# A change to a kernel

A Trainium2 kernel in Tile. Each change is traced through the code before it is run; then its result is given, and at the end why.

## The inputs

From the reference program:

~~~python
kernel_name = 'mk_gnn_resnorm_d1_gnn_r8_859a8e'
_drawn_inputs = setup_inputs
def setup_inputs(seed: int=0):
    np.random.seed(seed)
    _w = jnp.asarray
    def _rec_inputs():
        import jax
        import jax.numpy as jnp
        _gk = jax.random.key(seed)
        x = -0.0003713 + 1 * jax.random.normal(jax.random.fold_in(_gk, 1), (12500, 128), jnp.float32)
        src = jax.random.randint(jax.random.fold_in(_gk, 2), (200000,), 0, 12500, jnp.int32)
        dst = jax.random.randint(jax.random.fold_in(_gk, 3), (200000,), 0, 12500, jnp.int32)
        _o = jnp.argsort(dst, stable=True)
        src = src[_o]
        dst = dst[_o]
        edge_type_8 = jax.random.randint(jax.random.fold_in(_gk, 12), (200000,), 0, 8, jnp.int32)
        return (x, src, dst, edge_type_8)
    x, src, dst, edge_type_8 = _rec_inputs()
    def _L0_gnn_setup():
        import jax, jax.numpy as jnp
        import numpy as np
        N_NODES = 12500
        N_EDGES = 200000
        HIDDEN = 128
        N_REL = 8
        N_BASES = 8
        N_LAYERS = 2
        def _rgcn_conv(x, src, dst, et, basis, comp, root, bias):
            W = jnp.einsum('rb,bio->rio', comp, basis)
            xw = jnp.einsum('ni,rio->nro', x, W)
            msgs = xw[src, et]
            seg = dst * N_REL + et
            summed = jax.ops.segment_sum(msgs, seg, num_segments=N_NODES * N_REL)
            cnt = jax.ops.segment_sum(jnp.ones((msgs.shape[0],), x.dtype), seg, num_segments=N_NODES * N_REL)
            mean = summed / jnp.maximum(cnt, 1.0)[:, None]
            agg = mean.reshape(N_NODES, N_REL, HIDDEN).sum(axis=1)
            return agg + x @ root + bias
        key = jax.random.key(seed)
        ks = jax.random.split(key, 8)
        x = jax.random.normal(ks[0], (N_NODES, HIDDEN), dtype=jnp.float32)
        edge_index = jax.random.randint(ks[1], (2, N_EDGES), 0, N_NODES, dtype=jnp.int64)
        edge_type = jax.random.randint(ks[2], (N_EDGES,), 0, N_REL, dtype=jnp.int64)
        s = 1.0 / np.sqrt(HIDDEN)
        basis = jax.random.normal(ks[3], (N_LAYERS, N_BASES, HIDDEN, HIDDEN), dtype=jnp.float32) * s
        comp = jax.random.normal(ks[4], (N_LAYERS, N_REL, N_BASES), dtype=jnp.float32) * (1.0 / np.sqrt(N_BASES))
        root = jax.random.normal(ks[5], (N_LAYERS, HIDDEN, HIDDEN), dtype=jnp.float32) * s
        bias = jnp.zeros((N_LAYERS, HIDDEN), dtype=jnp.float32)
        return {'x': x, 'edge_index': edge_index, 'edge_type': edge_type, 'basis': basis, 'comp': comp, 'root': root, 'bias': bias}
    _L0_gnn_all = _L0_gnn_setup()
    _L0_gnn_in = {k: v for k, v in _L0_gnn_all.items() if k in ('basis', 'comp', 'root', 'bias')}
    del _L0_gnn_all
    return {'x': x, 'src': src, 'dst': dst, 'edge_type_8': edge_type_8, 'L0_gnn_basis': _L0_gnn_in['basis'], 'L0_gnn_comp': _L0_gnn_in['comp'], 'L0_gnn_root': _L0_gnn_in['root'], 'L0_gnn_bias': _L0_gnn_in['bias']}
def setup_inputs(seed=0):
    import zlib
    import numpy as np
    out = dict(_drawn_inputs(seed))
    spreads = {'L0_gnn_bias': (0.0, 0.1)}
    factors = {}
    for name, (base, spread) in spreads.items():
        noise = np.random.default_rng([zlib.crc32(name.encode()), seed]).standard_normal(out[name].shape)
        drawn = base * np.exp(spread * noise) if base else spread * noise
        out[name] = jnp.asarray(drawn.astype(out[name].dtype))
    for name, factor in factors.items():
        out[name] = (out[name] * factor).astype(out[name].dtype)
    return out
~~~

## The kernel

This version passes the check below. Parts that the changes do not touch are left out, as marked.

~~~python
from contextlib import ExitStack
import concourse.bass as bass
import concourse.tile as tile
from concourse import mybir
from concourse.masks import make_identity
from concourse._compat import with_exitstack
F32 = mybir.dt.float32
F16 = mybir.dt.float16
I32 = mybir.dt.int32
BF16 = mybir.dt.bfloat16
AF = mybir.ActivationFunctionType
ALU = mybir.AluOpType
AX = mybir.AxisListType
PSUM = bass.MemoryType.PSUM
DRAM = bass.MemoryType.DRAM
P_MAX = 128
@with_exitstack
def general_path(
    ctx: ExitStack,
    tc: tile.TileContext,
    x: bass.AP,
    src: bass.AP,
# ... lines 23 to 29 left out
):
    nc = tc.nc
    P = 128
    N, D = x.shape
    E = src.shape[0]
    L, NB = basis.shape[0], basis.shape[1]
    R = comp.shape[1]
    NT = (N + P - 1) // P
    G = 4
    NACC = 2
    T = -(-E // (P * G)) * G
    NG = T // G
    FULL = E // T
    TAIL = E - FULL * T
    ROWS = NT * P * R
    SPARE = N * R + R
    assert SPARE + P <= ROWS and D == P and FULL == P - 1 and R * NT <= 1024
    const = ctx.enter_context(tc.tile_pool(name="g_const", bufs=1))
    dram = ctx.enter_context(tc.tile_pool(name="g_dram", bufs=1, space=DRAM))
    src_i = const.tile([P, T], I32, name="src_i")
    key_f = const.tile([P, T], F32, name="key_f")
    lo_h = const.tile([P, T], F16, name="lo_h")
    hk_f = const.tile([P, T], F32, name="hk_f")
    pad0 = 96
    with tc.tile_pool(name="g_edges", bufs=1) as ep:
        dst_i = ep.tile([P, T], I32, name="dst_i")
        et_i = ep.tile([P, T], I32, name="et_i")
        for dst_t, a, fill in ((src_i, src, 0), (dst_i, dst, N), (et_i, et, 0)):
            nc.vector.memset(dst_t[pad0:P, TAIL:], fill)
            for p0, p1 in ((0, 112), (112, FULL)):
                nc.sync.dma_start(dst_t[p0:p1, :], a[p0 * T:p1 * T].rearrange("(p t) -> p t", t=T))
            nc.sync.dma_start(dst_t[FULL:P, :TAIL], a[FULL * T:E].rearrange("(p t) -> p t", p=1))
        ia = ep.tile([P, T], I32, name="ia")
        fa = ep.tile([P, T], F32, name="fa")
        etf = ep.tile([P, T], F32, name="etf")
# ... lines 65 to 69 left out
        ib = ep.tile([P, T], I32, name="ib")
        fb = ep.tile([P, T], F32, name="fb")
# ... lines 72 to 74 left out
    ident = const.tile([P, P], F32, name="ident")
    make_identity(nc, ident)
    jmp = const.tile([P, P], I32, name="jmp")
    nc.gpsimd.iota(jmp, pattern=[[1, P]], base=0, channel_multiplier=-1)
    earlier = const.tile([P, P], F32, name="earlier")
    nc.vector.tensor_scalar(earlier, jmp, 0.0, None, op0=ALU.is_lt)
    lo_io = const.tile([P, P], F16, name="lo_io")
    nc.gpsimd.iota(lo_io, pattern=[[1, P]], base=0, channel_multiplier=0,
                   allow_small_or_imprecise_dtypes=True)
    hk_io = const.tile([P, NT * R], F16, name="hk_io")
    nc.gpsimd.iota(hk_io, pattern=[[1, NT * R]], base=0, channel_multiplier=0,
                   allow_small_or_imprecise_dtypes=True)
    spare = const.tile([P, 1], F32, name="spare")
    nc.gpsimd.iota(spare, pattern=[[0, 1]], base=SPARE, channel_multiplier=1,
                   allow_small_or_imprecise_dtypes=True)
    eps = const.tile([P, 1], F32, name="eps")
    nc.vector.memset(eps, 1e-5)
    FREE = ROWS * D // P
    ZC = FREE // 14
    accs = [[dram.tile([ROWS, D], F32, name=f"acc{l}_{i}") for i in range(NACC)] for l in range(L)]
    h1_d = dram.tile([N, D], F32, name="h1_d")
    def zero(l, zeros):
        for c in range(FREE // ZC):
            for i in range(NACC):
                flat = accs[l][i].rearrange("(p k) f -> p (k f)", p=P)
                nc.sync.dma_start(flat[:, c * ZC:(c + 1) * ZC], zeros)
    w_sb = const.tile([P, L, R + 1, D], F32, name="w_sb")
    bias_sb = const.tile([P, L, D], F32, name="bias_sb")
    x_sb = const.tile([P, NT, D], F32, name="x_sb")
    h1_sb = const.tile([P, NT, D], F32, name="h1_sb")
    inv = const.tile([P, NT * R], F32, name="inv")
    idx = const.tile([P, T], I32, name="idx")
    def weights():
        with tc.tile_pool(name="g_wload", bufs=1) as wp:
            comp_sb = wp.tile([P, L * R * NB], F32, name="comp_sb")
# ... lines 110 to 113 left out
            for l in range(L):
                b_sb = wp.tile([P, NB, D], F32, name="b_sb")
# ... lines 116 to 125 left out
        NF = N // P
# ... lines 127 to 131 left out
    def edges(l, table, cnt):
        AHEAD = 3
        with ExitStack() as es:
            gp = es.enter_context(tc.tile_pool(name=f"g_gp{l}", bufs=AHEAD + 2))
            wk = es.enter_context(tc.tile_pool(name=f"g_wk{l}", bufs=2))
            pk_p = es.enter_context(tc.tile_pool(name=f"g_pk{l}", bufs=3, space=PSUM))
            pa_p = es.enter_context(tc.tile_pool(name=f"g_pa{l}", bufs=3, space=PSUM))
            rows = {}
            def gather(g):
                rows[g] = gp.tile([P, G, D], F32, name="rows")
                for j in range(G):
                    t = g * G + j
                    nc.gpsimd.indirect_dma_start(
                        out=rows[g][:, j, :], out_offset=None, in_=table,
                        in_offset=bass.IndirectOffsetOnAxis(ap=src_i[:, t:t + 1], axis=0))
            for g in range(min(AHEAD, NG)):
                gather(g)
            for g in range(NG):
                ts = slice(g * G, (g + 1) * G)
                pk = pk_p.tile([P, G, P], F32, name="pk")
# ... lines 152 to 154 left out
                same = wk.tile([P, G, P], F32, name="same", bufs=3)
                nc.vector.tensor_tensor(same, pk, key_f[:, ts].unsqueeze(2).to_broadcast([P, G, P]),
                                        op=ALU.is_equal)
                if l == 0:
                    dup = wk.tile([P, G, P], F32, name="dup")
                    nc.vector.tensor_tensor(dup, same, earlier[:, None, :].to_broadcast([P, G, P]),
                                            op=ALU.mult)
                    n_dup = wk.tile([P, G], F32, name="n_dup")
                    nc.vector.tensor_reduce(n_dup, dup, axis=AX.X, op=ALU.max)
                    off = wk.tile([P, G], F32, name="off")
# ... lines 165 to 167 left out
                    lo1 = wk.tile([P, G, P], F16, name="lo1")
# ... lines 169 to 171 left out
                    hk1 = wk.tile([P, G, NT * R], F16, name="hk1")
# ... lines 173 to 182 left out
                pa = pa_p.tile([P, G, D], F32, name="pa")
                for j in range(G):
                    nc.tensor.matmul(pa[:, j, :], same[:, j, :], xg[:, j, :], start=True, stop=True)
                sums = gp.tile([P, G, D], F32, name="sums")
# ... lines 187 to 189 left out
                for j in range(G):
                    t = g * G + j
                    nc.gpsimd.indirect_dma_start(
                        out=accs[l][t % NACC],
                        out_offset=bass.IndirectOffsetOnAxis(ap=idx[:, t:t + 1], axis=0),
                        in_=sums[:, j, :], in_offset=None, compute_op=ALU.add)
    def nodes(l, h_sb):
        last = l == L - 1
        with ExitStack() as es:
            sp = es.enter_context(tc.tile_pool(name=f"g_sp{l}", bufs=2))
            wk = es.enter_context(tc.tile_pool(name=f"g_nw{l}", bufs=2))
            pt_p = es.enter_context(tc.tile_pool(name=f"g_pt{l}", bufs=2, space=PSUM))
            po_p = es.enter_context(tc.tile_pool(name=f"g_po{l}", bufs=2, space=PSUM))
            for nt in range(NT):
# ... lines 204 to 206 left out
                for i in range(NACC):
                    si = sp.tile([P, R * D], F32, name=f"s{i}")
# ... lines 209 to 211 left out
                diag = wk.tile([P, R, P], F32, name="diag")
# ... lines 213 to 215 left out
                mT = wk.tile([P, R + 1, P], F32, name="mT")
                for r0 in range(0, R + 1, 4):
                    r1 = min(r0 + 4, R + 1)
                    pt = pt_p.tile([P, 4, P], F32, name=f"pt{r0}", bufs=2)
# ... lines 220 to 227 left out
                po = po_p.tile([P, D], F32, name="po")
                for r in range(R + 1):
                    nc.tensor.matmul(po[:n], mT[:, r, :n], w_sb[:, l, r, :], start=(r == 0), stop=(r == R))
                y = wk.tile([P, D], F32, name="y")
                nc.vector.tensor_add(y[:n], po[:n], bias_sb[:n, l, :])
                h_new = wk.tile([P, D], F32, name="h_new") if last else h1_sb[:, nt, :]
# ... lines 234 to 238 left out
                v = wk.tile([P, D], F32, name="v")
                nc.vector.tensor_add(v[:n], h_new[:n], x_sb[:n, nt, :])
                st = wk.tile([P, nc.vector.BN_STATS_DIM], F32, name="st")
                nc.vector.bn_stats(st[:n], v[:n])
                mv = wk.tile([P, nc.vector.BN_AGGR_DIM], F32, name="mv")
                nc.vector.bn_aggr(mv[:n], st[:n])
                rs = wk.tile([P, 1], F32, name="rs")
                nc.scalar.activation(rs[:n], mv[:n, 1:2], AF.Sqrt, bias=eps[:n])
                nc.vector.reciprocal(rs[:n], rs[:n])
                o = wk.tile([P, D], F32, name="o")
                nc.vector.tensor_scalar(o[:n], v[:n], mv[:n, 0:1], rs[:n], op0=ALU.subtract, op1=ALU.mult)
                nc.scalar.dma_start(out[n0:n0 + n, :], o[:n])
    with tc.tile_pool(name="g_cntp", bufs=1, space=PSUM) as cp:
        cnt = cp.tile([P, 2, 512], F32, name="cnt")
        with tc.tile_pool(name="g_zp", bufs=1) as zp:
            zeros = zp.tile([P, ZC], F32, name="zeros")
# ... lines 255 to 266 left out
class Plan:
    def __init__(self, tc, lanes):
        nc = tc.nc
        self.engines = {"PE": nc.tensor, "ACT": nc.scalar, "DVE": nc.vector, "POOL": nc.gpsimd, "SP": nc.sync}
        self.sems = {e: tc.alloc_semaphore(f"s_{e}") for e in self.engines}
        self.lanes = {}
        for kind, n in lanes.items():
            for i in range(n):
                self.sems[kind, i] = tc.alloc_semaphore(f"s_{kind}{i}")
# ... lines 276 to 282 left out
    def mark(self, eng):
        self.signals[eng].add(self.count[eng])
# ... lines 285 to 287 left out
        def need(d, op):
            proc, at = self.ops[op][0:2]
            d[proc] = max(d.get(proc, 0), at)
# ... lines 291 to 360 left out
    def landed(self, stores):
        for p in self.last:
            if (p[0] in ("hw", "aq")) == stores:
                self.engines["SP"].wait_ge(self.sems[p], self.count[p])
class Ring:
    def __init__(self, pool, n, shape, dtype, name):
        self.name, self.at = name, 0
        self.tiles = n if pool is None else [pool.tile(shape, dtype, name=f"{name}{i}") for i in range(n)]
    def take(self):
        i = self.at
        self.at = (i + 1) % len(self.tiles)
        return self.tiles[i], (self.name, i)
# ... lines 373 to 386 left out
):
    nc = tc.nc
    P = 128
    N, D = x.shape
    E = src.shape[0]
    L, NB = basis.shape[0], basis.shape[1]
    R = comp.shape[1]
    NT = (N + P - 1) // P
    K = P // R
    T = -(-E // P)
    LAST = E - (T - 1) * P
    B = -(-T // P)
    BF = T // P
    TL = T - BF * P
    Q = 8
    NQ = -(-T // Q)
    G = 8
    NG = -(-T // G)
    GB = P // G
    HALO = 48
    C = P + 2 * HALO
    W = P + HALO
    S4 = 4
    AHEAD = 5
    CLOSE = 2
    LATE = 6
    H = R // 2
    S = 8
    GN = P * S
    NX = -(-N // GN)
    HA = 24
    FIRST = 10
    TABLE = 50
    SOLO = 50
    FLAG = 100
    SOON = 16
    LAG = 3
    DONE = NT - 4
    FULL = NQ - 4
    assert D == P and R * K == P and B == BF + 1 and 1 < TL and LAST < P and BF % 4 == 0 and Q == G and N % 2 == 0
    assert FULL == NQ - 4
    main = slice(HALO, HALO + P)
    const = ctx.enter_context(tc.tile_pool(name="const", bufs=1))
    dram = ctx.enter_context(tc.tile_pool(name="dram", bufs=1, space=DRAM))
    psum = ctx.enter_context(tc.tile_pool(name="psum", bufs=1, space=PSUM))
    def keep(shape, dtype, name):
        return const.tile(shape, dtype, name=name)
    y_d = dram.tile([N * R, D], F32, name="y_d")
    w_d = dram.tile([L, R * D, D], F32, name="w_d")
    idx = keep([P, B * P], I32, "idx")
    idy = keep([P, B * P], I32, "idy")
    kr = keep([P, B * P], F32, "kr")
    w = keep([P, B * P], F32, "w")
    near = keep([P, B * P], F32, "near")
    pos = keep([P, B, 2 * R], F32, "pos")
    w_sb = keep([P, L, R + 1, D], F32, "w_sb")
    bias_t = keep([P, L], F32, "bias_t")
    eps = keep([P, 1], F32, "eps")
    ones = keep([P, 1], F32, "ones")
    ident = keep([P, P], F32, "ident")
    id_h = keep([P, P], F16, "id_h")
    jmp = keep([P, P], I32, "jmp")
    iota_f = keep([P, 2 * P], F32, "iota_f")
    part = keep([P, 1], I32, "part")
    over = {}
    at = HA * P
    def early(n, dtype, name, cells):
        nonlocal at
        over[name] = (at, at + n, cells)
        at += n
        return lambda arena: arena[:, over[name][0]:over[name][1]].bitcast(dtype)
    eq_f = [early(S4 * 4 * C // 2, F16, f"eq{i}", [("eq", i, s) for s in range(S4)]) for i in range(2)]
    low_f = early(4 * C, I32, "low", ["low"])
    key_f = early(4 * C // 2, F16, "key", ["key"])
    b_f = early(L * NB * D, F32, "b_sb", [("b_sb", l) for l in range(L)])
    src_f = early(B * P, I32, "src_i", [("src", b) for b in range(B)] + [("src", BF, 1), ("pad", "src")])
    tu_f = [early(4 * P, F32, f"tu{i}", [("tu", i)] + [("tu", i, b) for b in range(4)]) for i in range(3)]
    dx_f = early(B * C, I32, "dx", [("dx", b) for b in range(B)] + [("dx", 0, n) for n in (1, 2, 3)]
                 + [("dx", BF, 1), ("pad", "dx")])
    ex_f = early(B * C, I32, "ex", [("ex", b) for b in range(B)] + [("ex", 0, n) for n in (1, 2, 3)]
                 + [("ex", BF, 1), ("pad", "ex")])
    arena = keep([P, max(at, NT * P)], F32, "arena")
    hT = arena[:, :NT * P]
    dx, ex = (f(arena).rearrange("p (b c) -> p b c", b=B) for f in (dx_f, ex_f))
    src_i = src_f(arena).rearrange("p (b c) -> p b c", b=B)
    b_sb = b_f(arena).rearrange("p (l c) -> p l c", l=L)
    key = key_f(arena).rearrange("p (b c) -> p b c", b=4)
    low = low_f(arena).rearrange("p (b c) -> p b c", b=4)
    turns = Ring(None, [f(arena).rearrange("p (b c) -> p b c", b=4) for f in tu_f], None, None, "tu")
    eqs = Ring(None, [f(arena).rearrange("p (s b c) -> p s b c", s=S4, b=4) for f in eq_f], None, None, "eq")
    def h_cells(j):
        return [("h", j)] + [c for a, b, cells in over.values() if a < (j + 1) * P and b > j * P for c in cells]
    comp_sb = keep([P, L * R * NB], F32, "comp_sb")
    first = keep([P, B], F32, "first")
    mine = keep([P, GB], F32, "mine")
    base = keep([P, B, GB // 2, 2], F32, "base")
    small = {n: keep([P, 1], t, n) for n, t in (
        ("nb_i", I32), ("nb_n", F32), ("p_in", I32), ("p_inf", F32), ("p_g", I32), ("p_gf", F32),
        ("p_r", I32), ("p_rf", F32), ("p_b", I32), ("p_bf", F32))}
    pick = keep([P, NB + K], F32, "pick")
    mix = keep([P, L * R], F32, "mix")
    mixer = keep([P, L * R, K], F32, "mixer")
    sel = keep([P, G, K], F32, "sel")
    spread = keep([P, B, GB], F32, "spread")
    rows_r = Ring(const, AHEAD + 2, [P, Q, D], F32, "rows")
    dm_t = keep([P, 2, Q * 2 * P], F32, "dm")
    sT_r = Ring(const, 2, [P, R, G, K], F32, "sT")
    pl_r = Ring(const, 3, [P, 2 * P], F32, "pl")
    ys_r = Ring(const, 4, [P, D], F32, "ys")
    carry_r = Ring(const, 2, [P, P], F32, "carry")
    id_k = keep([P, P], F32, "id_k")
    id_r = keep([P, P], F32, "id_r")
    nfirst = keep([P, B], F32, "nfirst")
    yr_r = Ring(const, 2, [P, R, D], F32, "y_row")
    xg_r = Ring(const, 2, [P, S, D], F32, "x_g")
    wide_r = Ring(const, 2, [P, GN], F32, "wide")
    st_r = Ring(const, 2, [P, S, nc.vector.BN_STATS_DIM + nc.vector.BN_AGGR_DIM + 1], F32, "st")
    bank = psum.tile([P, 4 * P], I32, name="cols")
    cols = bank[:, :P].bitcast(F16)
    key_p = bank[:, P:P + 2 * W].bitcast(F16).rearrange("p (b c) -> p b c", b=4)
    s_b = [(psum.tile([P, 4, P], F32, name=f"s{i}"), ("ps", i)) for i in range(2)]
    y_full = (psum.tile([P, 4, P], F32, name="y"), ("py", 0))
    y_b = [(y_full[0][:, 0, :], y_full[1])]
    po_b = [(psum.tile([P, 4, P], F32, name=f"po{i}"), ("po", i)) for i in range(2)]
    pt_b = (psum.tile([P, 4, P], F32, name="pt"), ("pt", 0))
    ct_b = (psum.tile([P, 4, P], F32, name="ct"), ("ct", 0))
    y_b.append((ct_b[0][:, 0, :], ct_b[1]))
    fails = keep([P, B + 4], F32, "fails")
    fix = keep([P, 3], F32, "fix")
    fix_i = keep([P, 1], I32, "fix_i")
    real = keep([P, B], F32, "real")
    part_f = keep([P, 1], F32, "part_f")
    span = keep([P, B], F32, "span")
    lsp = keep([P, 2], F32, "lsp")
    off = keep([P, B], F32, "off")
    o2 = keep([P, B], F32, "o2")
    nb_f = keep([1, 1], F32, "nb_f")
    plan = Plan(tc, {"hw": 8, "aq": 4, "gq": 4})
    plan.seen, plan.last = {}, {}
    def vec(emit, reads=(), writes=()):
        plan.add("DVE", emit, reads, writes)
    def act(emit, reads=(), writes=()):
        plan.add("ACT", emit, reads, writes)
    def pe(emit, reads=(), writes=()):
        plan.add("PE", emit, reads, writes)
    def pool(emit, reads=(), writes=()):
        plan.add("POOL", emit, reads, writes)
    def load(out_t, in_t, reads=(), writes=(), q="SP"):
        e = nc.sync if q == "SP" else nc.scalar
        plan.add(q, lambda: e.dma_start(out_t, in_t), reads, writes, lane="hw" if q == "SP" else "aq")
    def copy(out_t, in_t, reads, writes):
        act(lambda: nc.scalar.activation(out_t, in_t, AF.Copy), reads, writes)
    def vcopy(out_t, in_t, reads, writes):
        vec(lambda: nc.vector.tensor_copy(out_t, in_t), reads, writes)
    def in_turn(emits):
        def emit():
            for e in emits:
                last = e()
            return last
        return emit
    rows_g = {}
    def floats(t, n):
        return t[:, n * P:(n + 1) * P]
    mixer_f = mixer.rearrange("p m k -> p (m k)")
    fix_rows, fix_dm = jmp.bitcast(F32), mixer_f
    fix_rows_c, fix_dm_c = ["jmp"], ["mixer"]
    y_done = [("y_d", j) for j in range(NT - 2)] + [("y_d", j, k) for j in (NT - 2, NT - 1) for k in (0, 1)]
    def gather(l, q):
        if q >= NQ:
            return
        t, cell = rows_r.take()
        rows_g[l, q] = (t, cell)
        ids = idx if l == 0 else idy
        b = q * Q // P
        reads = [("idy" if l else "idx", b)]
        if l == 0 and q == 0:
            reads = [("idx0", 0), ("idx0", Q // 2)]
        if l == 1 and q == 0:
            reads += y_done[:DONE]
        if l == 1 and q == SOON // Q:
            reads += y_done + ["fix_i"]
        table_t = x if l == 0 else y_d[:DONE * P * R, :] if q < SOON // Q else y_d
        fixes = l == 1 and q == SOON // Q
        def some(i0, i1):
            def emit():
                ins = []
                if fixes:
                    ins.append(nc.gpsimd.indirect_dma_start(
                        out=fix_rows, out_offset=None, in_=y_d,
                        in_offset=bass.IndirectOffsetOnAxis(ap=fix_i[:, 0:1], axis=0)))
                for i in range(i0, i1):
                    ins.append(nc.gpsimd.indirect_dma_start(
                        out=t[:, i - q * Q, :], out_offset=None, in_=table_t,
                        in_offset=bass.IndirectOffsetOnAxis(ap=ids[:, i:i + 1], axis=0)))
                return ins
            return emit
        i0, n = q * Q, in_quad(q)
        after = [("done", l)] if q >= NQ - LATE else []
        if q == NQ - 2:
            for h in range(2):
                plan.add("POOL", some(i0 + h * 4, i0 + h * 4 + 4), reads, [cell + (h,)], lane="gq", n=4, after=after)
        elif l == 1 and q == NQ - 1:
            for i in range(n):
                plan.add("POOL", some(i0 + i, i0 + i + 1), reads, [cell + (i,)], lane="gq", n=1, after=after)
        else:
            plan.add("POOL", some(i0, i0 + n), reads,
                     [cell + (0,), cell + (1,)] + (fix_rows_c if fixes else []), lane="gq",
                     n=n + fixes, after=after)
    def gathers(l, o):
        if o + AHEAD < NQ - LATE:
            gather(l, o + AHEAD)
        elif NQ - LATE <= o + CLOSE < NQ:
            gather(l, o + CLOSE)
        return o + CLOSE == NQ - 1
    def mixers():
        for op, val, a, f in ((ALU.logical_shift_right, 4, "p_b", "p_bf"), (ALU.bitwise_and, K - 1, "p_r", "p_rf")):
            vec(lambda op=op, val=val, a=a: nc.vector.tensor_single_scalar(small[a], part, val, op=op), ["part"], [a])
            vec(lambda a=a, f=f: nc.vector.tensor_copy(small[f], small[a]), [a], [f])
        vec(lambda: nc.vector.tensor_scalar(pick[:, :NB], iota_f[:, :NB], small["p_bf"], None, op0=ALU.is_equal),
            ["iota", "p_bf"], ["pick0"])
        vec(lambda: nc.vector.tensor_scalar(pick[:, NB:NB + K], iota_f[:, :K], small["p_rf"], None, op0=ALU.is_equal),
            ["iota", "p_rf"], ["pick1"])
        c3 = comp_sb.rearrange("p (m b) -> p m b", b=NB)
        vec(lambda: nc.vector.tensor_tensor(c3, c3, pick[:, None, :NB].to_broadcast([P, L * R, NB]), op=ALU.mult),
            ["pick0"], ["comp"])
        vec(lambda: nc.vector.tensor_reduce(mix, c3, axis=AX.X, op=ALU.add), ["comp"], ["mix"])
        vec(lambda: nc.vector.tensor_tensor(mixer, mix.unsqueeze(2).to_broadcast([P, L * R, K]),
                                            pick[:, None, NB:NB + K].to_broadcast([P, L * R, K]), op=ALU.mult),
            ["mix", "pick1"], ["mixer"])
    def weights(l, banks):
        o, oc = yr_r.tiles[l], ("y_row", l)
        of = o.rearrange("p r d -> p (r d)")
        for h in range(2):
            b, bc = banks[h]
            pe(lambda b=b, h=h: nc.tensor.matmul(b.rearrange("p t d -> p (t d)"),
                                                 mixer[:, l * R:(l + 1) * R, :].rearrange("p r k -> p (r k)"),
                                                 b_sb[:, l, h * 4 * P:(h + 1) * 4 * P], start=True, stop=True),
               ["mixer", ("b_sb", l)], [bc])
            copy(of[:, h * 4 * P:(h + 1) * 4 * P], b.rearrange("p t d -> p (t d)"), [bc], [oc + (h,)])
        load(w_d[l].rearrange("(p i) o -> p (i o)", i=R), of, [oc + (0,), oc + (1,)], [("w_d", l)])
        load(w_sb[:, l, :R, :], w_d[l].rearrange("(r i) o -> i r o", r=R), [("w_d", l)], [("w", l, r) for r in range(R)])
    def rows(a, t0, n, c0, c1):
        return bass.AP(tensor=a.tensor, offset=a.offset + t0 * P + c0, ap=[[P, n], [1, c1 - c0]])
    def blocks(a, b0, b1, c0, c1):
        return bass.AP(tensor=a.tensor, offset=a.offset + b0 * P * P + c0,
                       ap=[[P, P], [P * P, b1 - b0], [1, c1 - c0]])
    groups = [(0, 1)] + [(b, min(b + 4, B)) for b in range(1, B, 4)]
    def load_ends(b0, b1):
        for q, a, t, nm in (("ACT", dst, dx, "dx"), ("SP", et, ex, "ex")):
            load(t[:, b0:min(b1, BF), :], blocks(a, b0, min(b1, BF), -HALO, P + HALO), [],
                 [(nm, b) for b in range(b0, min(b1, BF))], q)
            if b1 == B:
                load(t[:TL - 1, BF, :], rows(a, BF * P, TL - 1, -HALO, P + HALO), [("pad", nm)], [(nm, BF)], q)
                load(t[TL - 1:TL, BF, :HALO + LAST], rows(a, T - 1, 1, -HALO, LAST), [("pad", nm)],
                     [(nm, BF, 1)], q)
    def ends(nm, b0, b1):
        return [(nm, b) for b in range(b0, b1)] + ([(nm, BF, 1)] if b1 == B else [])
    def start():
        for q, t in (("SP", 0), ("ACT", Q // 2)):
            load(idx[:, t:t + Q // 2], bass.AP(tensor=src.tensor, offset=src.offset + t * P,
                                               ap=[[1, P], [P, Q // 2], [1, 1]]), [], [("idx0", t)], q)
        load(src_i[:, 0, :], rows(src, 0, P, 0, P), [], [("src", 0)], "ACT")
        pool(lambda: nc.gpsimd.iota(jmp, pattern=[[1, P]], base=0, channel_multiplier=-1), [], ["jmp"])
        pool(lambda: nc.gpsimd.iota(part, pattern=[[0, 1]], base=0, channel_multiplier=1), [], ["part"])
        pool(lambda: nc.gpsimd.iota(iota_f, pattern=[[1, 2 * P]], base=0, channel_multiplier=0,
                                    allow_small_or_imprecise_dtypes=True), [], ["iota"])
        pool(lambda: nc.gpsimd.iota(dx[:, BF, :], pattern=[[1, C]], base=N - (TL - 1) * P - HALO - LAST,
                                    channel_multiplier=P), [], [("pad", "dx")])
        vec(lambda: nc.vector.memset(dx[0:1, 0, :HALO], -1), [], [("dx", 0)])
        vec(lambda: nc.vector.memset(ex[0:1, 0, :HALO], R), [], [("ex", 0)])
        vec(lambda: nc.vector.memset(src_i[:, BF, :], 0), [], [("pad", "src")])
        vec(lambda: nc.vector.memset(ex[:, BF, :], R), [], [("pad", "ex")])
        vec(lambda: nc.vector.tensor_scalar(ident, jmp, 0.0, None, op0=ALU.is_equal), ["jmp"], ["ident"])
        for q, a, t, nm in (("ACT", dst, dx, "dx"), ("SP", et, ex, "ex")):
            load(t[0:1, 0, HALO:], rows(a, 0, 1, 0, P + HALO), [], [(nm, 0, 1)], q)
            load(t[1:113, 0, :], rows(a, 1, 112, -HALO, P + HALO), [], [(nm, 0, 2)], q)
            load(t[113:P, 0, :], rows(a, 113, P - 113, -HALO, P + HALO), [], [(nm, 0, 3)], q)
        load(src_i[:, 1:BF, :], blocks(src, 1, BF, 0, P), [], [("src", b) for b in range(1, BF)])
        load(src_i[:TL - 1, BF, :], rows(src, BF * P, TL - 1, 0, P), [("pad", "src")], [("src", BF)])
        load(src_i[TL - 1:TL, BF, :LAST], rows(src, T - 1, 1, 0, LAST), [("pad", "src")], [("src", BF, 1)])
        load(comp_sb, bass.AP(tensor=comp.tensor, offset=comp.offset, ap=[[0, P], [1, L * R * NB]]), [],
             ["comp"], "ACT")
        load(b_sb[:, 0], basis[0].rearrange("b (h i) o -> (b h) (i o)", i=R), [], [("b_sb", 0)])
        load_ends(*groups[1])
        for l in range(L):
            load(w_sb[:, l, R, :], root[l], [], [("w", l, R)], "ACT")
        for l in range(L):
            load(bias_t[:, l:l + 1], bass.AP(tensor=bias.tensor, offset=bias.offset + l * D, ap=[[1, P], [1, 1]]), [],
                 [("bias_t", l)], "ACT")
        load(b_sb[:, 1], basis[1].rearrange("b (h i) o -> (b h) (i o)", i=R), [], [("b_sb", 1)])
        for g in groups[2:]:
            load_ends(*g)
    def turned(by, dst_t, name, src_t, src_c, b0, b1, skip=0):
        pt, pc = pt_b
        nb = b1 - b0
        def emit():
            for b in range(nb):
                last = nc.tensor.transpose(pt[:, b, :], src_t[:, b, :], ident)
            return last
        pe(emit, [src_c, "ident"], [pc])
        o = dst_t[:, b0 * P + skip:b1 * P]
        i = pt[:, :nb, :].rearrange("p b t -> p (b t)")[:, skip:]
        cells = [(name, b) for b in range(b0, b1)]
        if by == "ACT":
            copy(o, i, [pc], cells)
# ... lines 692 to 696 left out
        def emit():
            for b in range(nb):
                for i, (t, _, m, _) in enumerate(parts):
                    last = nc.tensor.matmul(pt[:, b, :], t[:, b, :], m, start=(i == 0), stop=(i == len(parts) - 1))
            return last
# ... lines 702 to 709 left out
    def sources(b0, b1):
        t, c = turns.take()
        vec(lambda: nc.vector.tensor_copy(t[:, :b1 - b0, :], src_i[:, b0:b1, :]), ends("src", b0, b1), [c])
        turned("DVE", idx, "idx", t, c, b0, b1, Q if b0 == 0 else 0)
# ... lines 714 to 742 left out
            def emit(ss=ss, eq=eq, s0=s0):
                for s in ss:
                    nc.tensor.matmul(ct[:, :nb, :], id_h, eq[:, s - s0, :nb, main], start=(s == 1), stop=False)
                    last = nc.tensor.matmul(ct[:, :nb, :], id_h, eq[:, s - s0, :nb, HALO - s:HALO + P - s],
                                            start=False, stop=(s == HALO - 1))
                return last
# ... lines 749 to 779 left out
        def emit():
            for b in range(nb):
                last = nc.tensor.transpose(pt[:, b, :], nr[:, b, :], ident)
            return last
# ... lines 784 to 886 left out
        def count():
            for j in range(SOON):
                nc.tensor.matmul(pt[:, 0, j:SOON], every, f[:, :SOON - j], start=(j == 0), stop=False)
            return nc.tensor.matmul(pt[:, 0, :SOON], after_me, f, start=False, stop=True)
# ... lines 891 to 905 left out
            def collect(half=half, hots=hots):
                for i in range(Q):
                    last = nc.tensor.matmul(pt[:, 0, :3], hots[i // 4][0][:, i % 4, :], vals[:, half * Q + i, :],
                                            start=(i == 0), stop=(i == Q - 1))
                return last
# ... lines 911 to 921 left out
    def check_all():
        pt, pc = pt_b
        pb = pt.rearrange("p b t -> p (b t)")
        pe(lambda: nc.tensor.matmul(pb[0:1, :B + 4], ones, fails, start=True, stop=True),
           ["ones"] + [("fails", b) for b in range(B + 4)], [pc])
        vec(lambda: nc.vector.tensor_reduce(nb_f, pb[0:1, :B + 4], axis=AX.X, op=ALU.max), [pc], ["nb_f"])
        vec(lambda: nc.vector.tensor_copy(bad, nb_f), ["nb_f"], ["bad"])
    def rows_of(j):
        return min(P, N - j * P)
    def tiles_of(g):
        return min(G, T - g * G)
    def in_quad(q):
        return min(Q, T - q * Q)
    dms, sT, ys, pl, ym = {}, {}, {}, {}, {}
    acc, carry, vs, xs, xT, wide = {}, {}, {}, {}, {}, {}
    def slot_hots(q):
        t, c = dms2[q] = dm2_r.take()
        i0 = q * Q
        vec(in_turn([lambda i=i: nc.vector.tensor_scalar(
            t[:, i, :], cols[:, :2 * K], kr[:, i0 + i:i0 + i + 1], w[:, i0 + i:i0 + i + 1], op0=ALU.is_equal,
            op1=ALU.mult) for i in range(Q)]),
            ["cols", "rel", ("wt", q * Q // P)], new(c))
    def slot_place(q):
        o, oc = pl[q] = pl2_r.take()
        vec(lambda: nc.vector.tensor_scalar(o, cols, pos[:, q // (2 * R), q % (2 * R):q % (2 * R) + 1], None,
                                            op0=ALU.is_equal),
            ["cols", "pos"], new(oc))
    def onehot(l, q, g=None):
        if l == 1:
            for p in range(q - LAG, FULL if q == FULL + 1 else q - LAG + 1):
                if 0 <= p < FULL and p not in pl:
                    slot_place(p)
            plan.mark("DVE")
        if l == 1 and q < FULL:
            slot_hots(q)
            plan.mark("DVE")
# ... lines 958 to 995 left out
    def shape_of(n):
        m = min(GN, N - n * GN)
        return (P, S) if m == GN else (m // 2, 2)
    def in_rows(a, n):
        p, k = shape_of(n)
        return a[n * GN:n * GN + p * k, :].rearrange("(p s) d -> p (s d)", s=k)
    ends_at = [(j, rows_of(j)) for j in range((NX - 1) * S, NT)]
    assert len(ends_at) == 2
    def load_x(n):
        if n >= NX:
            return
        p, k = shape_of(n)
        t, c = xs[n] = xg_r.take()
        if n == NX - 1:
            for s, (j, p) in enumerate(ends_at):
                load(t[:p, s, :], x[j * P:j * P + p, :], [], [c])
            return
        load(t[:p, :k, :].rearrange("p s d -> p (s d)"), in_rows(x, n), [], [c])
    def by_slot(t, n):
        p, k = shape_of(n)
        return t[:, :p * k].rearrange("f (p s) -> f s p", s=k)
# ... lines 1017 to 1020 left out
        def first_step():
            t, c = xs[n]
            if h == 0:
                xT[n] = wide_r.take()
            def emit():
                for s in range(m):
                    r = ends_at[s][1] if n == NX - 1 else p
                    last = nc.tensor.transpose(pt[:, s, :r], t[:r, 4 * h + s, :], ident[:r, :r])
                return last
            pe(emit, [c, "ident"], [pc])
        def second_step(copy=copy):
            o, oc = xT[n]
            if n == NX - 1:
                for s, (_, r) in enumerate(ends_at):
                    copy(o[:, s * P:s * P + r], pt[:, s, :r], [pc], [oc + (s,)])
                return
            copy(by_slot(o, n)[:, 4 * h:4 * h + m, :], pt[:, :m, :p], [pc], [oc + (h,)])
        return first_step, second_step
    def x_cols(j):
        n = rows_of(j)
        o, oc = xT[j * P // GN]
        return o[:, j * P % GN:j * P % GN + n], [oc + (0,), oc + (1,)]
    def two_blocks(g):
        return (g + 1) // 2 - 1
# ... lines 1045 to 1048 left out
        def some(i0, i1):
            def emit():
                for i in range(i0, i1):
                    last = nc.tensor.matmul(s_b[i // 4][0][:, i % 4, :], t[:, i, :],
                                            d[:, i, :], start=True, stop=True)
                return last
            return emit
# ... lines 1056 to 1061 left out
    def take_means(o, half=None):
        n = in_quad(o)
        if o not in sT:
            sT[o] = sT_r.take()
        t, c = sT[o]
        for h in range(-(-n // 4)) if half is None else (half,):
            m = min(4, n - 4 * h)
            s, sc = s_b[h]
            copy(t[:, :, 4 * h:4 * h + m, :].rearrange("p r t k -> p t r k"),
                 s[:, :m, :].rearrange("p t (r k) -> p t r k", k=K), [sc], [c + (h,)])
    def product(g):
        nt = tiles_of(g)
        m = nt * K
        t, c = sT.pop(g)
        y, yc = ym[g] = y_b[0]
        def emit():
            for r in range(R):
                last = nc.tensor.matmul(y[:m], t[:, r, :nt, :].rearrange("p t k -> p (t k)"), w_sb[:, 0, r, :],
                                        start=(r == 0), stop=(r == R - 1))
            return last
        pe(emit, [c + (0,), c + (1,)] + [("w", 0, r) for r in range(R)], [yc])
    def take_product(g):
        m = tiles_of(g) * K
        y, yc = ym.pop(g)
        o, oc = ys[g] = ys_r.take()
        copy(o[:m], y[:m], [yc], [oc])
# ... lines 1088 to 1103 left out
        def emit():
            ins = nc.tensor.matmul(a, o[:m], t[:m], start=opens, stop=last and not root_in)
            if root_in:
                ins = nc.tensor.matmul(a[:, :rows_of(k)], w_sb[:, 0, R, :], xt, start=False, stop=last)
            return ins
# ... lines 1109 to 1145 left out
        def carry_step():
            if k + 1 < NT:
                a, ac = acc[k]
                nt, ncell = carry[k + 1] = carry_r.take()
                vec(lambda: nc.vector.tensor_scalar(nt, a[:, P:], bias_t[:, l:l + 1], None, op0=ALU.add),
                    [ac, ("bias_t", l)], [ncell])
# ... lines 1152 to 1158 left out
            def first_step():
                pe(lambda: nc.tensor.matmul(hb[:n].rearrange("p r d -> p (r d)"), hT[:, j * P:j * P + n],
                                            w_sb[:, 1, k * H:(k + 1) * H, :].rearrange("p r d -> p (r d)"),
                                            start=True, stop=True),
                   [("h", j)] + [("w", 1, r) for r in range(k * H, (k + 1) * H)], [bc])
            def second_step(copy=copy):
                if split and k == 1:
                    vec(lambda: nc.vector.tensor_copy(yr[:n, H:, :], hb[:n]), [bc], [yrc + (k,)])
                else:
                    copy(yr[:n, k * H:(k + 1) * H, :], hb[:n], [bc], [yrc + (k,)])
                if split:
                    load(y_d[j * P * R:(j * P + n) * R, :].rearrange("(p r) d -> p r d", r=R)[:, k * H:(k + 1) * H, :],
                         yr[:n, k * H:(k + 1) * H, :], [yrc + (k,)], [("y_d", j, k)])
                elif k == 1:
                    stores.append(lambda: load(
                        y_d[j * P * R:(j * P + n) * R, :].rearrange("(p r) d -> p (r d)", r=R),
                        yr[:n].rearrange("p r d -> p (r d)"), [yrc + (0,), yrc + (1,)], [("y_d", j)], "ACT"))
# ... lines 1176 to 1192 left out
    def home(where, n, *cell):
        a = taken[where]
        taken[where] += n
        assert taken[where] <= homes[where].shape[1], where
        old[cell] = homes_c[where]
        return homes[where][:, a:a + n], cell
# ... lines 1199 to 1212 left out
    def new(cell):
        if cell in touched:
            return [cell]
        touched.add(cell)
        return [cell] + old[cell]
    hb = {}
    def open_block(k):
        n = rows_of(k)
        t, c = hb_b[k % 4]
        copy(t[:, :n], hT[:, k * P:k * P + n], [("h", k)], new(c))
        plan.mark("ACT")
        hb[k] = t, c
    def slot_numbers():
        ki = idx
        cells = [("kr", b) for b in range(B)]
        ic = homes_c["idx"]
        vec(lambda: nc.vector.tensor_copy(ki, kr), cells, ic)
        vec(lambda: nc.vector.tensor_single_scalar(ki, ki, K - 1, op=ALU.bitwise_and), [], ic)
        vec(lambda: nc.vector.tensor_copy(kr, ki), ic, cells + ["rel"])
        odd = kr.rearrange("p (t b) -> p t b", b=2)[:, :, 1]
        vec(lambda: nc.vector.tensor_scalar(odd, odd, float(K), None, op0=ALU.add), cells, ["rel"])
        plan.mark("DVE")
# ... lines 1235 to 1238 left out
        def emit():
            for i in range(Q):
                last = nc.tensor.matmul(m0[i // 2 * 2 * K:(i // 2 + 1) * 2 * K, :], d[:, i, :], t[:, i, :],
                                        start=i % 2 == 0, stop=i % 2 == 1)
            return last
# ... lines 1244 to 1263 left out
        def emit():
            ins = nc.tensor.matmul(a, o[:m], t[:m], start=opens, stop=last and not root_in and not fixed)
            if fixed:
                ins = nc.tensor.matmul(a, fix_rows, fix_dm, start=False, stop=last and not root_in)
            if root_in:
                ins = nc.tensor.matmul(a[:, :rows_of(k)], w_sb[:, 1, R, :], ht[:, :rows_of(k)], start=False, stop=last)
            return ins
# ... lines 1271 to 1282 left out
        def some(i0, i1):
            def emit():
                for i in range(i0, i1):
                    ins = nc.tensor.matmul(a, t[:, i, :], d[:, i, :],
                                           start=(opens and i == 0), stop=(last and i == n - 1))
                    if i == 0 and root_in:
                        nc.tensor.matmul(a[:, :rows_of(k)], w_sb[:, 1, R, :], ht, start=False, stop=False)
                return ins
            return emit
# ... lines 1292 to 1308 left out
    def first_sums():
        xt, xc = xs[NX - 1]
        for i, ((_, p), (b, bc)) in enumerate(zip(ends_at, po_b)):
            pe(lambda i=i, p=p, b=b: nc.tensor.matmul(b[:p, 0, :], ident[:p, :p], xt[:p, i, :], start=True, stop=False),
               [xc, "ident"], [bc])
        k = NT - 1
        a, ac = acc[k] = acc_b[k % 2]
        m = rows_of(k)
        ht, hc = hb[k]
        pe(lambda: nc.tensor.matmul(a[:, :m], w_sb[:, 1, R, :], ht[:, :m], start=True, stop=False),
           [hc, ("w", 1, R)], [ac])
    def last_norm(i):
# ... lines 1321 to 1326 left out
        A, M = nc.vector.BN_STATS_DIM, nc.vector.BN_AGGR_DIM
        t = st[:p, i, :]
        def turn():
            pe(lambda: nc.tensor.matmul(y, vt[:, i * P:i * P + p], ident, start=False, stop=True),
               [vc + (j,), "ident"], [bc])
        def stats():
            vec(lambda: nc.vector.bn_stats(t[:, :A], y), [bc], [sc + (i, 0)])
            vec(lambda: nc.vector.bn_aggr(t[:, A:A + M], t[:, :A]), [sc + (i, 0)], [sc + (i, 1)])
            act(lambda: nc.scalar.activation(t[:, A + M:], t[:, A + 1:A + 2], AF.Sqrt, bias=eps[:p]),
                [sc + (i, 1), "eps"], [sc + (i, 2)])
        def one_by():
            vec(lambda: nc.vector.reciprocal(t[:, A + M:], t[:, A + M:]), [sc + (i, 2)], [sc + (i, 3)])
        def scale():
            vec(lambda: nc.vector.tensor_scalar(z, y, t[:, A:A + 1], t[:, A + M:], op0=ALU.subtract, op1=ALU.mult),
                [sc + (i, 1), sc + (i, 3), bc, xc], [xc + (i,)])
            load(out[j * P:j * P + p, :], z, [xc + (i,)], [("out", NX - 1, i)], ("SP", "ACT")[i])
        return turn, stats, one_by, scale
    def norm(n):
# ... lines 1345 to 1348 left out
        A, M = nc.vector.BN_STATS_DIM, nc.vector.BN_AGGR_DIM
        z = xt[:p]
        halves = [(h, min(4, k - 4 * h)) for h in range(-(-k // 4))]
        def turn(h, m):
            b, bc = po_b[h]
            def emit():
                for s in range(m):
                    last = nc.tensor.transpose(b[:p, s, :], by_slot(vt, n)[:, 4 * h + s, :], ident)
                return last
            pe(emit, [vc + (j,) for j in range(n * S, min(n * S + S, NT))] + ["ident"], [bc])
            plan.mark("PE")
        def add(h, m):
            b, bc = po_b[h]
            zh = z[:, 4 * h:4 * h + m, :]
            vec(lambda: nc.vector.tensor_add(zh, b[:p, :m, :], zh), [bc, xc], [xc + (0,)])
            plan.mark("DVE")
        def each(f):
            return in_turn([lambda s=s: f(s) for s in range(k)])
        def stats():
            vec(each(lambda s: nc.vector.bn_stats(st[:p, s, :A], z[:, s, :])), [xc + (0,)], [sc + (0,)])
        def aggr():
            vec(each(lambda s: nc.vector.bn_aggr(st[:p, s, A:A + M], st[:p, s, :A])), [sc + (0,)], [sc + (1,)])
        def root_of():
            act(lambda: nc.scalar.activation(st[:p, :k, A + M], st[:p, :k, A + 1], AF.Sqrt, bias=eps[:p]),
                [sc + (1,), "eps"], [sc + (2,)])
        def one_by():
            vec(lambda: nc.vector.reciprocal(st[:p, :k, A + M], st[:p, :k, A + M]), [sc + (2,)], [sc + (3,)])
        def scale():
            vec(each(lambda s: nc.vector.tensor_scalar(z[:, s, :], z[:, s, :], st[:p, s, A:A + 1], st[:p, s, A + M:],
                                                       op0=ALU.subtract, op1=ALU.mult)),
                [sc + (1,), sc + (3,)], [xc + (0,)])
        def store():
            cut = p // 16 * 16
            for q, p0, p1 in (("SP", 0, cut), ("ACT", cut, p)):
                if p1 > p0:
                    load(in_rows(out, n)[p0:p1], xt[p0:p1, :k, :].rearrange("p s d -> p (s d)"), [xc + (0,)],
                         [("out", n, q)] + ([xc] if p0 == 0 else []), q)
# ... lines 1386 to 1389 left out
    def sup(q):
        return (q * Q + G) // (2 * G) - 1
    def load_flag():
        engines = {"PE": mybir.EngineType.PE, "ACT": mybir.EngineType.Activation, "DVE": mybir.EngineType.DVE,
                   "POOL": mybir.EngineType.Pool, "SP": mybir.EngineType.SP}
        def emit():
            _, (plan.redo,) = nc.values_load_multi_w_load_instructions(
                bad, engines=list(engines.values()), min_val=0, max_val=P_MAX)
        for e in engines:
            plan.add(e, emit if e == "SP" else lambda: None, ["bad"])
    def run(gen, n):
        for _ in range(n):
            if next(gen, gen) is gen:
                return True
        return False
# ... lines 1405 to 1432 left out
    def prep():
        for i in range(1, len(groups)):
            if i + 1 < len(groups):
                sources(*groups[i + 1])
                yield
            yield from counts(i)
    parts = prep()
    def checks():
        weights(1, (pt_b, pt_b))
        yield
        for b in range(B):
            yield from check_edges(b)
        yield from check_span()
        yield from check_place()
        yield from fix_list()
# ... lines 1448 to 1463 left out
    def end():
        for k, step in ending:
            step()
            if k >= 0:
                tables.extend(table(k))
        ending.clear()
    def close(k):
        if k is not None:
            a, b = finish(0, k)
            opened.append(a)
            ending.append((k, b))
# ... lines 1475 to 1529 left out
    def table_now():
        a, b = tables.pop(0)(pt_b)
        a()
        b()
        batch(None)
    def placed(o):
        close(place(o))
        for step in opened:
            step()
        opened.clear()
        end()
# ... lines 1541 to 1592 left out
    def opened_by(q):
        return q == 0 or sup(q - 1) != sup(q), q == NQ - 1 or sup(q + 1) != sup(q)
    def opening(p):
        if 2 <= p < NQ and sup(p) != sup(p - 1):
            open_block(sup(p))
    def closed(j):
        if j >= 0 and opened_by(j)[1]:
            a, b = finish(1, sup(j))
            a()
            plan.mark("DVE")
            ending.append((sup(j), b))
    def ended():
        for j, step in ending:
            step()
            plan.mark("DVE")
            n = j // S
            if j >= 0 and j % S == S - 1:
                norm(n)
                if n + 2 < NX:
                    todo.extend([lambda: None] * 2 + [lambda n=n: load_x(n + 2)])
        ending.clear()
    for q in range(NQ):
        near_end = q >= FULL
        if q == FLAG:
            load_flag()
        plan.lazy = not near_end
        k = sup(q)
        if gathers(1, q):
            pool(lambda: nc.gpsimd.drain())
        opens, last = opened_by(q)
        if opens and q >= FULL:
            acc[k] = acc_b[k % 2]
        if q == NQ - 1:
# ... lines 1626 to 1642 left out
        late = q - LAG
        if q < FULL:
            slot_sums(q)
            if late >= 0:
                place_sums(late, sup(late), *opened_by(late))
        if q == FULL:
            closed(late - 1)
            for p in range(late, FULL):
                place_sums(p, sup(p), *opened_by(p))
                closed(p)
                ended()
        if q >= FULL:
            add_rows(q, k, opens, last)
        onehot(1, q + 2)
        if q < FULL - 1:
            opening(late + 2)
        elif q >= FULL:
            opening(q + 2)
        if todo:
            todo.pop(0)()
        for i in range(2):
# ... lines 1664 to 1671 left out
            if not near_end:
                break
        if q == FULL - 1:
            for p in range(late + 2, FULL + 2):
                opening(p)
        while near_end and todo:
# ... lines 1678 to 1680 left out
def kernel_body(
    ctx: ExitStack,
    tc: tile.TileContext,
    x: bass.AP,
    src: bass.AP,
    dst: bass.AP,
    et: bass.AP,
    basis: bass.AP,
    comp: bass.AP,
    root: bass.AP,
    bias: bass.AP,
    out: bass.AP,
):
    nc = tc.nc
    flag = ctx.enter_context(tc.tile_pool(name="flag", bufs=1))
    bad = flag.tile([1, 1], I32, name="bad")
    plan = ordered_path(tc, bad, x, src, dst, et, basis, comp, root, bias, out)
    every = [mybir.EngineType.PE, mybir.EngineType.Activation, mybir.EngineType.DVE, mybir.EngineType.Pool,
             mybir.EngineType.SP]
    tc.mark_branch_hint_location("redo", "LikelyTaken", every)
    with tc.tile_critical(sync_engine=mybir.EngineType.Pool):
        plan.emit()
    with tc.If(plan.redo > 0, label="redo"):
        with tc.tile_critical():
            plan.landed(True)
        general_path(tc, x, src, dst, et, basis, comp, root, bias, out)
    with tc.tile_critical():
        plan.landed(True)
_INS = ["x", "src", "dst", "edge_type_8", "L0_gnn_basis", "L0_gnn_comp", "L0_gnn_root", "L0_gnn_bias"]
_OUTS = [((12500, 128), "float32")]
def kernel(**inputs):
    import numpy as _np
    import concourse.bacc as _bacc
    import concourse.tile as _tile
    from concourse import mybir as _mybir
    from concourse.bass_utils import run_bass_kernel_spmd as _run
    nc = _bacc.Bacc("TRN2", target_bir_lowering=False, num_devices=1)
    arrays, args = {}, []
    for name in _INS:
        a = _np.ascontiguousarray(inputs[name])
        arrays[f"in_{name}_dram"] = a
        args.append(nc.dram_tensor(f"in_{name}_dram", a.shape, _mybir.dt.from_np(a.dtype), kind="ExternalInput").ap())
    for i, (shape, dtype) in enumerate(_OUTS):
        dt = _mybir.dt.from_np(_np.dtype(dtype))
        args.append(nc.dram_tensor(f"out_{i}_dram", shape, dt, kind="ExternalOutput").ap())
    with _tile.TileContext(nc) as tc:
# ... lines 1727 to 1731 left out
~~~

## The check

Each version is built for the chip and then run in the instruction-level simulator with its race detector on. The run must end, and the outputs must be finite and agree with the reference within bounds. A version can fail by a data race, a semaphore race, a deadlock, NaN or inf, wrong values, a read of memory that it has not written, or a refusal by the build. The simulator fills memory that was never written with NaN and refuses most reads of bytes that still belong to an earlier tile. Tile gives a tile its slot at its first write; tiles of one tag take their slots in the order in which the code first writes them, while other ready work may be reordered; a deadlock over slots is found when the kernel is built.

## Change 1, to the kernel above

~~~diff
--- before.py
+++ after.py
@@ -545,6 +545,13 @@
             return last
         return emit
     rows_g = {}
+    blank = keep([P, P // 2], F32, "blank").bitcast(mybir.dt.uint8)
+    paused, pauses = tc.alloc_semaphore("s_pause"), [0]
+    def pause(n):
+        if pauses[0]:
+            nc.gpsimd.wait_ge(paused, pauses[0])
+        nc.gpsimd.memset(blank[:, :n], 0).then_inc(paused, 1)
+        pauses[0] += 1
     def floats(t, n):
         return t[:, n * P:(n + 1) * P]
     mixer_f = mixer.rearrange("p m k -> p (m k)")
@@ -578,6 +585,12 @@
                     ins.append(nc.gpsimd.indirect_dma_start(
                         out=t[:, i - q * Q, :], out_offset=None, in_=table_t,
                         in_offset=bass.IndirectOffsetOnAxis(ap=ids[:, i:i + 1], axis=0)))
+                    n = (0, P // 2, P, 2 * P, 0, 0)[q // 32] if q < FULL else 0
+                    if n:
+                        pause(n)
+                if q // 32 == 4:
+                    pause(2 * P)
+                    pause(2 * P)
                 return ins
             return emit
         i0, n = q * Q, in_quad(q)
~~~

### Trace

1. The hunks, in order.
   - Hunk 1 adds an SBUF tile `blank` from the pool `const`, `[P, P // 2]` F32 seen as uint8, and a semaphore `s_pause`. It also adds a Python counter `pauses` and a helper `pause(n)` that issues a Pool wait and a Pool memset.
   - Hunk 2, inside `emit` of `some` in `gather(l, q)`, calls `pause(n)` after each gather of some groups. It makes two more calls at the end when `q // 32 == 4`. No PSUM bank or existing tile is named.

2. Sizes. `P // 2` is 64 floats, so 256 bytes per partition, and as uint8 the view is `[128, 256]`. The largest slice is `blank[:, :2 * P]`, which is 256 bytes and exactly the end of the tile. The others are 64 and 128 bytes. No slice runs over. `bitcast` with a change of element size is already used on slices (`bank[:, :P].bitcast(F16)`), and `bitcast` without one on a whole tile in `jmp.bitcast(F32)`. Those two uses together cover the form here, though not in one expression.

3. Python scoping: does the new `n` disturb the outer `n = in_quad(q)`? The assignment is inside `emit`, so `n` is local there, and it is assigned before `if n:`. The outer `n` is read by the `plan.add` calls in the scope of `gather` and is not changed. In `pause`, `pauses` is a list mutated in place. `blank` and `paused` are defined before any emit runs. Closed.

4. Tuple index. T = ceil(200000/128) = 1563, NQ = ceil(1563/8) = 196, FULL = 192. The condition `if q < FULL` is evaluated first, so the tuple is indexed only for q // 32 in 0..5, and it has six entries. For q = 192..195, n is 0. Those groups have q // 32 == 6, so the second test is false too. The split emissions at NQ-2 and at NQ-1 get nothing new.

5. Number of pauses per layer, if both layers gather every group:
   - q 32..63: 32 × 8 = 256, of 64 bytes each.
   - q 64..95: 256, of 128 bytes.
   - q 96..127: 256, of 256 bytes.
   - q 128..159: n = 0 in the loop, then two at the end, 64 in all.

   That is 832 per layer and 1664 in total. The DMA lanes count far higher: about 1563 gathers a layer over four lanes at 16 each is some 6252 per lane per layer. The new value is not an unusual magnitude beside that.

6. Semaphore sequence. First trip (l=0, q=32, i=256): `pauses[0]` is 0, so there is no wait. The memset increments to 1 and the counter becomes 1. Second trip: `wait_ge(paused, 1)`, memset, value 2. In the middle, the 833rd pause, first of layer 1, waits for 832, which all of layer 0's memsets supply. The last waits for 1663 and makes 1664. Can different increments meet one wait? Only the memset increments `paused`. Each is issued after the wait for the previous one, so at each wait exactly one increment is outstanding. Nothing clears the semaphore. Closed as a semaphore race.

7. Deadlock: each wait needs only an earlier memset on the same queue. That memset has no wait of its own beyond its predecessor's and needs no DMA. Pool therefore always advances past it. The groups' own waits belong to `emit` of Plan, which is left out; the added work only delays Pool between gathers. Delay alone cannot close a cycle, because no other engine waits on `paused`.

8. Data race on `blank`. Two successive memsets write the same bytes. The Trainium skill ("GPSIMD Engine Reference") says Pool instructions are no barrier between its cores, and that a wait on the producer's completion semaphore orders them. `wait_ge(paused, pauses[0])` stands exactly there. Nothing reads `blank`, so unwritten bytes are never consumed. The memset's other neighbours are the gathers, which write `rows` slots, read `ids` and touch other bytes.

9. Completion accounting of the gathers. `ins` still receives only the DMAs: 8 for an ordinary group, plus one with `fixes` at l=1, q=2, where q // 32 is 0 and no pause comes in. So `n=n + fixes` still matches. The memsets are not in `ins`, so their sole increment is `then_inc(paused, 1)`. How Plan's `emit` attaches waits and increments is left out. The returned list is the same in length and order.

10. Could the last memset overlap a later owner of `blank`'s bytes? It is issued at l=1, q=159. Gathers for q=160..195 follow on Pool, then `pool(lambda: nc.gpsimd.drain())`, before the critical section ends. `general_path` comes only after that section. The drain closes it.

11. Operand legality: uint8 memset on Pool into SBUF, unit step, value 0. The SBUF page of the Trainium skill lets a 1-byte dtype start anywhere, and start 0 is aligned anyway. No PSUM is involved.

12. Space, in bytes per partition, each tile rounded to 32.
   - idx, idy, kr, w, near: 5 × 6656 = 33280. pos 832. w_sb 9216.
   - bias_t, eps, ones, part 128. ident 512, id_h 256, jmp 512, iota_f 1024. Subtotal 45760.
   - Arena: 3072 + 3584 + 896 + 448 + 2048 + 1664 + 1536 + 2912 + 2912 = 19072 floats = 76288. Subtotal 122048.
   - comp_sb 512, first 64, mine 64, base 832, small 320, pick 96, mix 64, mixer 1024, sel 512, spread 832: 4320. Subtotal 126368.
   - rows 28672, dm 16384, sT 8192, pl 3072, ys 2048, carry 1024, id_k and id_r 1024, nfirst 64, y_row 8192, x_g 8192, wide 8192. st is 576 if the two BN dims are 6 and 2. Sum 85632. Subtotal 212000.
   - fails 96, real, span, off, o2 256, fix, fix_i, part_f, lsp, nb_f 160: 512. flag 32. Total 212544.

   The limit of about 208 KiB is 212992, leaving 448. With 256 more the total is 212800, leaving 192. It fits on the printed lines. A further tile on a left-out line, or a slightly smaller true limit, would be the one way to a refusal.

13. Values: no gather's operand, index or destination changed, and `blank` feeds nothing. If the gathers are ordered by their semaphores, as `reads` and `writes` state them, slower Pool issue leaves the results the same.

14. Weighing. No fault was met. The riskiest new access is the repeated memset of `blank`, closed by `nc.gpsimd.wait_ge(paused, pauses[0])`. The residual risk is space, with 192 bytes left by the printed count. The forecast is that the version builds, is slower on Pool, and agrees with the reference.

Verdict before the run: it passes the check (chance of passing: 88 in 100).

### Result

The version passed the check. It also gave the right result on a Trainium2 chip.

## Why change 1 passed

A near version was refused by the build:

~~~text
ValueError: Not enough space for pool "const" with 208.03125 kb per partition, max_allocated=0 in MemoryType.SB. There was 207.8125 kb per partition left
  Pool allocated at kernel.py:429
  line 1740, in kernel: kernel_body(tc, *args)
~~~

From that version to this one:

~~~diff
--- before.py
+++ after.py
@@ -546,5 +546,5 @@
         return emit
     rows_g = {}
-    blank = keep([P, P], F32, "blank").bitcast(mybir.dt.uint8)
+    blank = keep([P, P // 2], F32, "blank").bitcast(mybir.dt.uint8)
     paused, pauses = tc.alloc_semaphore("s_pause"), [0]
     def pause(n):
@@ -586,10 +586,10 @@
                         out=t[:, i - q * Q, :], out_offset=None, in_=table_t,
                         in_offset=bass.IndirectOffsetOnAxis(ap=ids[:, i:i + 1], axis=0)))
-                    n = (0, P, 2 * P, 4 * P, 0, 0)[q // 32] if q < FULL else 0
+                    n = (0, P // 2, P, 2 * P, 0, 0)[q // 32] if q < FULL else 0
                     if n:
                         pause(n)
                 if q // 32 == 4:
-                    pause(4 * P)
-                    pause(4 * P)
+                    pause(2 * P)
+                    pause(2 * P)
                 return ins
             return emit
~~~

The tightest place is the space of pool `const`. The build's message supplies the rule: the pool must fit in what is left after `flag`, which is 207.8125 kb, or 212800 bytes per partition.

In the near version, `keep([P, P], F32, "blank")` takes 512 bytes and brings the pool to 208.03125 kb, 213024 bytes. That is 224 bytes too many. Here `keep([P, P // 2], F32, "blank")` takes 256 bytes, so the pool needs 212768 bytes and 32 remain. Without `blank` the same pool needs 212512 bytes and has 288 to spare. The largest slice, `blank[:, :2 * P]` in uint8, ends exactly at byte 256.

The new writes are also ordered. All memsets start at byte 0 of `blank`, so they overlap, and the Trainium skill ("GPSIMD Engine Reference") says that completion gates what waits on the semaphore and does not hold back the next Pool instruction. `nc.gpsimd.wait_ge(paused, pauses[0])` stands before each memset after the first, and only `.then_inc(paused, 1)` raises that semaphore. No instruction reads `blank`, and the gathers keep their operands and their place in `ins`.

The trace in hindsight. The forecast was right. Steps 6, 8 and 12 decided it. Step 12's sum is exact for the pool: 212800 less 32 for `flag` is 212768 bytes, and the message's 213024 less 256 gives the same.

Its limit is false: "The limit of about 208 KiB is 212992, leaving 448", then "leaving 192". The message gives 212800 + 32 = 212832 bytes with `flag`, so the margins are 288 and 32. Step 14 repeats "192 bytes left"; the value is 32.

The run settles the doubt about tiles on left-out lines and the BN sizes. Steps 7 and 9 leaned on Plan's left-out `emit`; the check and the chip run both passed.

To carry over. When a change adds a persistent SBUF tile to a pool that is nearly full, sum the pool in bytes and compare it with what the builder reports as left, which here was 160 bytes under the nominal 208 KiB once `flag` is counted. When it adds repeated Pool writes to the same bytes of one buffer, check that a wait on the completion of the one before, or an explicit drain, stands between them.
